# A change to a kernel

A Trainium2 kernel in raw Bass. Each change is traced through the code before it is run; then its result is given, and at the end why.

## The inputs

From the reference program:

~~~python
kernel_name = 'mk_prb_d1_jaxref_r4_b4ee80'
~~~

The reference program's inputs, by name, type and shape:

~~~text
L0_attn_x: float32 [2, 2048, 256]
L0_attn_Wq: float32 [256, 256]
L0_attn_Wk: float32 [256, 256]
L0_attn_Wv: float32 [256, 256]
L0_attn_Wo: float32 [256, 256]
L0_attn_bo: float32 [256]
L0_ffn_router_w: float32 [8, 256]
L0_ffn_expert_w1: float32 [8, 1024, 256]
L0_ffn_expert_w2: float32 [8, 256, 1024]
~~~

## The kernel

This version passes the check below. Parts that the changes do not touch are left out, as marked.

~~~python
from contextlib import ExitStack
import concourse.bass as bass
from concourse import mybir
ALU = mybir.AluOpType
ACT = mybir.ActivationFunctionType
F32 = mybir.dt.float32
F16 = mybir.dt.float16
I32 = mybir.dt.int32
AX = mybir.AxisListType.X
P = 128
B, SEQ, D = 2, 2048, 256
TOK = B * SEQ
NT = TOK // P
NW = SEQ // P
HEADS, LH, DH = 16, 4, 16
GD = (HEADS - LH) * DH
LD = LH * DH
KC = D // P
E, F, TOPK = 8, 1024, 2
FC = F // P
G = 2 * P
NPAIR, NSING = TOK * TOPK // G, E - 1
NG = NPAIR + NSING
NB = 2 * NPAIR + NSING
HB = NB + NB % 2
CH = 6
XIN = max(D + E, CH * HB // 2)
# ... lines 28 to 33 left out
CQ, CK, CR, CV = 0, GD, 2 * GD, 2 * GD + E
NTOKC = CV + D
GA, GB = 128, 64
CTX = 1 + GA + GB + 1
CB = 1 + GA
VL = 2 * LD
VC = VL + CTX
# ... lines 41 to 44 left out
def block_kernel(nc, x, wq, wk, wv, wo, bo, rwt, w1c, w2c, out):
    with ExitStack() as ctx:
        def sb(name, shape, dt=F32):
            return ctx.enter_context(nc.sbuf_tensor(name, shape, dt))
        def sem(name):
            return ctx.enter_context(nc.semaphore(name))
        def pair(name, shape, dt=F32):
            return [sb(f"{name}{b}", shape, dt) for b in range(2)]
        xn_rows = nc.dram_tensor("xn_rows", (TOK + 1, D + E), F32).ap()
        w1h, w1l = sb("w1h", [P, E * KC * F], F16), sb("w1l", [P, E * KC * F], F16)
        w2h, w2l = sb("w2h", [P, E * FC * D], F16), sb("w2l", [P, E * FC * D], F16)
        stage = pair("stage", [P, F])
        wtok = [sb(f"wtok{n}", [P, KC, NTOKC], F16) for n in "hl"]
        wqk = [sb(f"wqk{n}", [P, KC, 2, LH, 2, DH], F16) for n in "hl"]
        wout = [sb(f"wout{n}", [P, 3, D], F16) for n in "hl"]
        wide_row, low_bit = sb("wide_row", [P, 1]), sb("low_bit", [P, 1])
        ident = sb("ident", [P, P])
        causal = sb("causal", [P, 3 * P])
        ctx_mask = sb("ctx_mask", [P, CTX])
        bias = sb("bias", [P, D])
        minus_half = sb("minus_half", [P, 1])
        ident16 = sb("ident16", [P, P], F16)
        xin, xb = pair("xin", [P, XIN]), pair("xb", [P, D])
        tables = sb("tables", [P, 2 * D])
        rows = pair("rows", [P, D + E])
        stats = pair("stats", [P, 6])
        mv, veps, rstd = sb("mv", [P, NT, 2]), sb("veps", [P, NT]), sb("rstd", [P, NT])
        xlast = pair("xlast", [P, 2 * D], F16)
        low_row = sb("low_row", [P, LH + 1])
# ... lines 74 to 87 stand in the diff
        ath, atl = pair("ath", [P, 3 * P], F16), pair("atl", [P, 3 * P], F16)
        bank = [ctx.enter_context(nc.psum_tensor(f"bank{n}", [P, 512], F32)) for n in range(8)]
        def view(t, off, *shape, dt=F32):
            n = 1
            for m in shape:
# ... lines 93 to 109 left out
        for name, shape, dt in (("m1", (NT,), F32), ("m2", (NT,), F32), ("pm", (NT,), F32), ("ed", (NT,), F32),
                                ("dn", (NT,), F32), ("g1", (NT,), F32), ("g2", (NT,), F32),
                                ("rk", (TOPK, NT), F32), ("ri", (TOPK, NT), I32), ("rp", (TOPK, NT), I32),
                                ("pos", (TOPK, NT), F32), ("blk", (TOPK, NT), F32), ("order", (E,), F32),
                                ("one", (E,), F32), ("pcol", (1,), F32), ("tok", (NT,), F32), ("jiota", (NG,), F32),
# ... lines 115 to 118 left out
            sm[name] = view(small, c0, *shape, dt=dt)
            c0 += n if dt is not F16 else (n + 1) // 2
        got_w, got_r, got_c = sem("got_w"), sem("got_r"), sem("got_c")
        pool_first, pool_const, zeroed, padded = sem("pool_first"), sem("pool_const"), sem("zeroed"), sem("padded")
        w_hi, w_lo, low_in, low_done = sem("w_hi"), sem("w_lo"), sem("low_in"), sem("low_done")
# ... lines 124 to 137 stand in the diff
        wsrc = {"q": ss[:, 0:2, :], "k": ss[:, 2:4, :], "v": spare[0][:, 0:2, :]}
        osrc = view(pt, 0, 3, D)
        rsrc = qs[0][:, 0:KC * E].rearrange("p (k e) -> p k e", k=KC)
        zero_rows = kt[0][:].rearrange("p a n -> p (a n)").bitcast(F32)
        half = E * KC * F // 2
# ... lines 143 to 145 left out
        def turned_x(t):
            if t >= NT - 2:
# ... lines 148 to 157 left out
        jobs = [(lambda n: wtok[n][:, :, CQ:CQ + GD], wsrc["q"][:, :, LD:D]),
                (lambda n: wtok[n][:, :, CK:CK + GD], wsrc["k"][:, :, LD:D]),
# ... lines 160 to 168 left out
        class Step:
            def __init__(self, eng, t):
                self.eng, self.t, self.b = eng, t, t % 2
            def has(self, off):
                return 0 <= self.t + off < NT
# ... lines 174 to 176 left out
            def row(self, off):
                return (self.t + off) % 2
            def window(self, off):
                return (self.t + off) // 2
            def odd(self, off):
                return (self.t + off) // 2 % 2
            def own(self, off):
                return slice(self.odd(off) * P, (self.odd(off) + 1) * P)
            def first_row(self, off):
                return (self.row(off) * NW + self.window(off)) * P
            def wait(self, semaphore, off):
                if self.t + off + 1 > 0:
                    self.eng.wait_ge(semaphore, self.t + off + 1)
            def wait_dma(self, semaphores, off):
                if self.window(off) >= 0:
                    self.eng.wait_ge(semaphores[self.row(off)], 16 * (self.window(off) + 1))
        def steps(eng, emit):
            for t in range(NT + 3):
                emit(Step(eng, t))
        def three(pe, dst, lhs, rhs, chunks):
            terms = [(k, a, c) for k in chunks for a, c in ((0, 0), (0, 1), (1, 0))]
            for n, (k, a, c) in enumerate(terms):
                ins = pe.matmul(dst, lhs(a, k), rhs(c, k), start=(n == 0), stop=(n == len(terms) - 1))
            return ins
# ... lines 201 to 214 stand in the diff
        oh1, oh2 = picked[:, 0], picked[:, 1]
        def part_of(t, off, *shape, dt=F32):
            n = 1
            for m in shape:
                n *= m
# ... lines 220 to 225 left out
        prod, rank, step_up = part_of(temp_a, 0, TOPK, NT, E), part_of(temp_a, 2 * TE, NT, E), part_of(temp_a, 3 * TE, NT, E)
        incl, reset = part_of(temp_b, 0, E, NT), part_of(temp_b, TE, E, NT)
        both, wide = part_of(temp_b, 2 * TE, NT, E, dt=F16), part_of(temp_b, 3 * TE, NT, E)
        small_e = [part_of(sm["te"], n * E, E, dt=I32 if n < 4 else F32) for n in range(15)]
        counts, blocks_i, pairs_i, odd_i, pairs, odd, pairs_to, odd_to, first_a, first_2, last_2, split_at, single, over, jump = \
            small_e
        hot_pos = [part_of(view(spare[0], m * (CH * P // 2), CH * P // 2), 0, CH, P, dt=F16) for m in range(2)]
        hot_blk = [part_of(xin[m], 0, CH, HB, dt=F16) for m in range(2)]
# ... lines 234 to 237 left out
        scores = part_of(temp_a, 0, NT, E)
        routed = sem("routed")
        gate_exp, counted, mapped = sem("gate_exp"), sem("counted"), sem("mapped")
        both_in, gates_in, reset_in, offs_in = sem("both_in"), sem("gates_in"), sem("reset_in"), sem("offs_in")
        wide_in, wide_stored, experts_in = sem("wide_in"), sem("wide_stored"), sem("experts_in")
        hot_in, summed, scanned = sem("hot_in"), sem("summed"), sem("scanned")
        slots_in, slots_known = sem("slots_in"), sem("slots_known")
        gathered = [sem(f"gathered{m}") for m in range(2)]
# ... lines 246 to 253 left out
        def route_gates(pool):
# ... lines 255 to 258 left out
            pool.tensor_tensor(wide, wide, rest, ALU.add).then_inc(wide_in, 1)
# ... lines 260 to 279 left out
        def columns_in(i):
            return min(CH, NT * TOPK - i * CH)
        def route_table(pe, i):
            last = columns_in(i) - 1
            pe.wait_ge(hot_in, CH * i + last + 1)
            for c in range(last + 1):
                ins = pe.matmul(b_out[:, i % 2 * P:i % 2 * P + NB], hot_pos[i % 2][:, c, :], hot_blk[i % 2][:, c, 0:NB],
                                start=(c == 0), stop=(c == last))
            ins.then_inc(mapped, 1)
        done = [0]
        def then(dve, ins):
            done[0] += 1
            ins.then_inc(routed, 1)
            dve.wait_ge(routed, done[0])
        def per_token(ap):
            return ap.unsqueeze(2).to_broadcast([P, NT, E])
        def per_expert(ap):
            return ap.unsqueeze(1).to_broadcast([P, NT, E])
# ... lines 298 to 303 left out
        def route_scores(dve):
            dve.wait_ge(s["sc_ps"], NT)
            dve.wait_ge(s["rl_in"], NT)
# ... lines 307 to 309 left out
        def route_second(dve):
            then(dve, dve.scalar_tensor_tensor(out=rest, in0=oh1, scalar=-BIG, in1=scores, op0=ALU.mult, op1=ALU.add))
            pick(dve, rest, sm["m2"], oh2)
            all_rows_stored(dve)
            dve.tensor_tensor(both, oh1, oh2, ALU.add).then_inc(both_in, 1)
            dve.tensor_tensor(sm["dn"], sm["m2"], sm["m1"], ALU.subtract).then_inc(gate_exp, 1)
        def route_scan(dve):
            dve.wait_ge(reset_in, 2)
            dve.wait_ge(counted, 1)
            dve.tensor_tensor_scan(incl.rearrange("p e t -> p (e t)"), reset.rearrange("p e t -> p (e t)"),
                                   b_totals, 0.0, ALU.mult, ALU.add).then_inc(scanned, 1)
        def route_weights(dve):
            dve.wait_ge(gate_exp, 2)
            then(dve, dve.tensor_scalar(sm["m1"], sm["ed"], 1.0, None, ALU.add))
            then(dve, dve.reciprocal(sm["g1"], sm["m1"]))
            dve.tensor_tensor(sm["g2"], sm["ed"], sm["g1"], ALU.mult).then_inc(gates_in, 1)
        def route_rank(dve):
            dve.wait_ge(scanned, 1)
            dve.wait_ge(counted, 2)
            then(dve, dve.tensor_tensor(rank, b_ranks.rearrange("p (t e) -> p t e", e=E), incl.rearrange("p e t -> p t e"),
                                        ALU.add))
        def route_blocks(dve):
            then(dve, dve.tensor_scalar(counts, incl[:, :, NT - 1], float(P - 1), None, ALU.add))
# ... lines 333 to 336 left out
            then(dve, dve.tensor_copy(odd, odd_i))
            then(dve, dve.tensor_tensor_scan(pairs_to, sm["one"], pairs, 0.0, ALU.mult, ALU.add))
            then(dve, dve.tensor_tensor_scan(odd_to, sm["one"], odd, 0.0, ALU.mult, ALU.add))
# ... lines 340 to 342 left out
            then(dve, dve.tensor_scalar(over, last_2[:, E - 1:E].to_broadcast([P, E]), float(2 * NPAIR), -1.0, ALU.max, ALU.add))
            then(dve, dve.tensor_tensor(single, over, odd_to, ALU.add))
            then(dve, dve.tensor_scalar(over, single, float(NB), None, ALU.is_equal))
            then(dve, dve.tensor_scalar(jump, last_2[:, E - 1:E].to_broadcast([P, E]), float(NB), None, ALU.subtract))
            then(dve, dve.tensor_tensor(over, over, jump, ALU.mult))
            then(dve, dve.tensor_tensor(single, single, over, ALU.add))
            then(dve, dve.tensor_scalar(split_at, pairs, float(G), None, ALU.mult))
            then(dve, dve.tensor_tensor(jump, single, last_2, ALU.subtract))
            ins = dve.tensor_scalar(jump, jump, float(P), None, ALU.mult).then_inc(offs_in, 1)
            dve.wait_ge(offs_in, 1)
        def route_slots(dve):
            then(dve, dve.tensor_tensor(step_up, rank, per_expert(split_at), ALU.is_ge))
            then(dve, dve.tensor_tensor(step_up, step_up, per_expert(jump), ALU.mult))
            then(dve, dve.scalar_tensor_tensor(out=rank, in0=per_expert(first_a), scalar=float(G), in1=rank,
                                               op0=ALU.mult, op1=ALU.add))
            then(dve, dve.tensor_tensor(rank, rank, step_up, ALU.add))
            then(dve, dve.tensor_tensor(prod, picked, rank.unsqueeze(1).to_broadcast([P, TOPK, NT, E]), ALU.mult))
            then(dve, dve.tensor_reduce(sm["rk"], prod, AX, ALU.add))
# ... lines 361 to 363 left out
            ins = dve.tensor_tensor(sm["blk"], sm["rk"], sm["pos"], ALU.subtract).then_inc(slots_known, 1)
            dve.wait_ge(slots_known, 1)
        def route_onehots(dve, i, first, many):
            dve.wait_ge(wide_in, 3)
            for c in range(first, min(first + many, columns_in(i))):
                k, tile = (i * CH + c) // NT, (i * CH + c) % NT
                dve.tensor_scalar(hot_pos[i % 2][:, c, :], sm["piota"], sm["pos"][:, k, tile:tile + 1], None, ALU.is_equal)
                dve.tensor_scalar(hot_blk[i % 2][:, c, :], sm["biota"], sm["blk"][:, k, tile:tile + 1],
                                  sm["tok"][:, tile:tile + 1], ALU.is_equal, ALU.mult).then_inc(hot_in, 1)
        def route_sum(dve, i):
            dve.wait_ge(mapped, i + 1)
            table = b_out[:, i % 2 * P:i % 2 * P + NB]
            if i == 0:
                dve.tensor_copy(tv, table).then_inc(summed, 1)
            else:
                dve.wait_ge(summed, i)
                dve.tensor_tensor(tv, tv, table, ALU.add).then_inc(summed, 1)
        def route_rows(dve):
            dve.wait_ge(summed, BATCHES)
            dve.tensor_scalar(slot_from, tv, float(HALF), None, ALU.add).then_inc(slots_in, 1)
        def route_targets(dve):
            then(dve, dve.tensor_scalar(ta, tv, 0.0, sm["pcol"], ALU.is_equal, ALU.mult))
            then(dve, dve.scalar_tensor_tensor(out=tv, in0=tv, scalar=0.0, in1=tv, op0=ALU.is_le, op1=ALU.add))
            then(dve, dve.scalar_tensor_tensor(out=slot_to, in0=tv, scalar=float(HALF - 1), in1=ta,
                                               op0=ALU.add, op1=ALU.add))
        def route_experts(dve):
            dve.wait_ge(s["stage_lo"], NT)
# ... lines 391 to 404 left out
        FQ = FC // 4
# ... lines 406 to 415 left out
        e = {n: sem("e_" + n) for n in names}
        scattered = [sem(f"scattered{m}") for m in range(2)]
        turned = [sem(f"turned{m}") for m in range(2)]
# ... lines 419 to 456 left out
            def wait(semaphore):
                eng.wait_ge(semaphore, value)
                eng.reg_add(value, value, 1)
            return wait
        with nc.Block() as block:
            @block.sync
            def _(sp):
# ... lines 464 to 466 left out
                def load_weights(t, off):
                    m, w = t.row(off), (w1c, w2c)[t.row(off)]
# ... lines 469 to 475 left out
                def step(t):
                    if t.has(-3):
                        b = t.row(-3)
                        t.wait(s["res_in"], -3)
                        sp.dma_start(out[DS(t.first_row(-3), P), :], res[b][:]).then_inc(res_stored[b], 16)
                    if t.has(-1):
                        b = t.row(-1)
# ... lines 483 to 494 left out
                    if t.t == HOT + 1:
                        store_gates()
                    if t.t in (NT - 1, NT):
                        turn_early(t.t - NT + 1)
# ... lines 499 to 511 left out
                def turn_early(n):
                    sp.wait_ge(s["stage_lo"], NT - 1)
# ... lines 514 to 526 left out
                sp.dma_start(osrc[:, 0, :], wo[LD:LD + GA, :]).then_inc(got_w, 16)
                for c in range(2):
                    sp.dma_start(osrc[c * GB:(c + 1) * GB, 1, :], wo[LD + GA:D, :]).then_inc(got_w, 16)
# ... lines 530 to 544 left out
            def _(pool):
# ... lines 546 to 554 left out
                def constants():
# ... lines 556 to 558 left out
                    pool.memset(ctx_mask[:], 1.0).then_inc(pool_const, 1)
# ... lines 560 to 569 left out
                    for c0, width in ((1, GA), (CB, GB)):
                        v = ctx_mask[:, c0:c0 + width].rearrange("p (h e) -> p h e", e=DH)
# ... lines 572 to 582 left out
                    for b in range(2):
                        pool.memset(raw[b][:, 0, :], 0.0).then_inc(raw_zero, 1)
# ... lines 585 to 595 left out
                    for half_ in range(2):
                        pool.iota(sm["tok"][:, half_ * NT // 2:(half_ + 1) * NT // 2], pattern=[[P, NT // 2]],
# ... lines 598 to 601 left out
                def rstd_of(q):
                    t = 2 * q
                    pool.wait_ge(s["veps_in"], t + 2)
                    pool.tensor_tensor(rstd[:, t:t + 2], veps[:, t:t + 2], minus_half[:].to_broadcast([P, 2]), ALU.pow)\
# ... lines 606 to 615 left out
                def step(t):
                    if t.has(-1):
                        b = t.row(-1)
                        t.wait(s["kexp_in"], -1)
                        pool.tensor_tensor(ke[b][:, 0:GD], ke[b][:, 0:GD], krelu[b][:], ALU.add).then_inc(s["ke_in"], 1)
                    if t.early(0):
                        rstd_of(t.early(0)[0] // 2)
                    if t.has(-2):
                        b = t.row(-2)
                        t.wait_dma(xb_loaded, -2)
                        pool.tensor_tensor(xb[b][:], xb[b][:], bias[:], ALU.add).then_inc(s["xb_in"], 1)
                    for u in t.early(1):
                        lower_half(u)
                    if t.has(0):
                        m = t.row(0)
                        hi, lo = ((w1h, w1l), (w2h, w2l))[m]
                        t.wait(s["stage_hi"], 0)
                        pool.tensor_scalar(stage[m][:], stage[m][:], WS, 1.0, ALU.mult, ALU.mult).then_inc(s["stage_up"], 1)
# ... lines 634 to 641 stand in the diff
                        t.wait(s["loch_in"], -2)
                        t.wait(s["pr_ps"], -4)
                        pool.tensor_tensor(atl[b][:, 2 * P:3 * P], attn[b][:, 0:P], ath[b][:, 2 * P:3 * P],
                                           ALU.subtract).then_inc(s["locl_in"], 1)
                    if t.has(0):
# ... lines 647 to 653 left out
                    if t.t == TABLE:
# ... lines 655 to 666 left out
                def scatter(i, m):
# ... lines 668 to 670 left out
                    for h in range(halves(i, m)):
# ... lines 672 to 676 left out
                        pool.indirect_dma_start(out=out, in_=yg[m][h][:], in_offset=None, compute_op=ALU.add,
# ... lines 678 to 687 left out
            def _(act):
# ... lines 689 to 697 left out
                for q in range(AHEAD):
                    if q == WEIGHTS_AT:
                        act.wait_ge(got_r, 16)
                        act.wait_ge(got_w, 16 * 14)
                        for dst, src in jobs:
                            act.activation(dst(0), src, ACT.Copy, scale=WS).then_inc(w_hi, 1)
                    for t in (2 * q, 2 * q + 1):
                        upper_half(t)
                    if q:
                        for t in (2 * q - 2, 2 * q - 1):
                            copy_turned(t, bank[t % 2])
                for t in (2 * AHEAD - 2, 2 * AHEAD - 1):
                    copy_turned(t, bank[t % 2])
# ... lines 711 to 714 left out
                def step(t):
                    if t.early(2):
                        copy_turned(t.early(2)[0], b_xnt)
                    if t.has(0):
                        b = t.row(0)
# ... lines 720 to 722 left out
                        if t.t == NW:
                            act.wait_ge(s["rl_in"], NT)
# ... lines 725 to 730 left out
                    if t.has(-2):
                        b = t.row(-2)
# ... lines 733 to 735 left out
                        act.activation(ath[b][:, 0:P], b_att[:, 0:P], ACT.Copy, scale=AS)
                        act.activation(attn[b][:, P:D], b_att[:, 3 * P:4 * P], ACT.Copy, scale=AS)
                        act.activation(ath[b][:, P:2 * P], b_att[:, P:2 * P], ACT.Copy,
                                       scale=wide_row[:]).then_inc(s["ath_in"], 1)
                    for half_ in range(2):
                        if t.has(-1):
                            b = t.row(-1)
                            t.wait(s[f"negmax{half_}"], -1)
                            t.wait(s["rrec_in"], -3)
                            for h in range(2 * half_, 2 * half_ + 2):
                                ins = act.activation(ss[:, h, :], ss[:, h, :], ACT.Exp, scale=-1.0,
                                                     bias=negmax[b][:, h:h + 1], accum_out=rsum[b][:, h:h + 1])
                            ins.then_inc(s[f"prob{half_}"], 1)
                        if half_ == 0 and t.early(2):
                            copy_turned(t.early(2)[1], b_xnt)
                    if t.has(-2):
                        b = t.row(-2)
# ... lines 753 to 755 left out
                    if t.has(0):
                        b = t.row(0)
                        t.wait(s["qk"], 0)
                        t.wait(s["qt_in"], -2)
                        act.activation(qm[b][:], b_xnt[:, D:D + P], ACT.Copy,
                                       scale=low_row[:, LH:LH + 1]).then_inc(s["qm_in"], 1)
                        t.wait(s["head3"], -2)
                        act.activation(kt[b][:, 0, t.own(0)], b_xnt[:, D + P:D + 2 * P], ACT.Copy,
                                       scale=QS * UN_XW).then_inc(s["kh_in"], 1)
                        t.wait(s["qsub_in"], 0)
                        act.activation(qs[b][:, 0:GD], qs[b][:, 0:GD], ACT.Exp, scale=UN_XW).then_inc(s["qexp_in"], 1)
                    if t.has(-1):
                        t.wait(s["pt_ps"], -1)
                        t.wait(s["att_ps"], -2)
                        act.activation(pt[:, 2:4, :, :], b_s[1][:].rearrange("p (h c n) -> p h c n", h=2, c=2),
                                       ACT.Copy).then_inc(s["ptb_in"], 1)
                        if t.t >= ACT_TURNS:
                            act.activation(pt[:, 0:2, :, :], b_s[0][:].rearrange("p (h c n) -> p h c n", h=2, c=2),
# ... lines 774 to 783 stand in the diff
                        act.activation(ke[b][:, 0:GD], ke[b][:, 0:GD], ACT.Exp, scale=-1.0).then_inc(s["kexp_in"], 1)
                        t.wait(s["att_ps"], -2)
                        t.wait(s["tok1"], 0)
                        v = val[b][t.odd(0)]
                        act.activation(v[:, 0:VL].rearrange("p (h c e) -> p h c e", h=LH, c=2),
                                       b_tok1[:, 0:LD].rearrange("p (h e) -> p h e", e=DH).unsqueeze(2)
                                       .to_broadcast([P, LH, 2, DH]), ACT.Copy, scale=UN_XW)
                        act.activation(v[:, VL + 1:VC - 1], b_tok1[:, LD:D], ACT.Copy,
                                       scale=UN_XW).then_inc(s["v_in"], 1)
# ... lines 793 to 821 left out
            def _(pe):
                def turn_x(t, at):
                    r = split_rows(t)
                    for k in range(2 * KC):
                        ins = pe.transpose(at[:, 0:D].bitcast(F16)[:, k * P:(k + 1) * P], r[:, k * P:(k + 1) * P], ident16[:])
                    ins.then_inc(s["xt_ps"], 1)
                def router_of(t):
                    pe.wait_ge(s["xt_in"], t + 1)
                    three(pe, b_out[:, place(t) * E:place(t) * E + E], halves_of(t), lambda c, k: wtok[c][:, k, CR:CR + E],
                          range(KC)).then_inc(s["sc_ps"], 1)
                pe.wait_ge(pool_first, 3)
                for t in range(2 * AHEAD):
# ... lines 834 to 836 left out
                    turn_x(t, bank[t % 2])
# ... lines 838 to 841 left out
                def scores_of(t, odd):
                    if t.has(-1):
                        b, c0 = t.row(-1), odd * 2 * P
                        for a in range(2):
                            for h in (odd, odd + 2):
                                if odd and a == 0:
                                    t.wait(s[f"head{h - 1}"], -1)
                                r = slice(32 * h, 32 * h + 32)
                                ins = pe.matmul(b_s[h // 2][:, c0:c0 + 2 * P], qt[b][r, :], kt[b][r, a, :],
# ... lines 851 to 862 stand in the diff
                        t.wait(s["atl_in"], -3)
                        t.wait(s["qgt_in"], -2)
                        t.wait(s["mask_in"], -2)
                        halves_ = [(slice(0, 64), state[b][:, 0, :]), (slice(64, P), state[b][:, 1, :])]
                        for r, st in halves_:
                            pe.matmul(b_att[r, 0:P], qgt[b][:, 0, r], st[:, 1:CB], start=True, stop=True)
                        for r, st in halves_:
                            ins = pe.matmul(b_att[r, P:2 * P], qgt[b][:, 1, r],
                                            st[:, CB:CB + GB].unsqueeze(1).to_broadcast([P, 2, GB]),
                                            start=True, stop=True)
                        ins.then_inc(s["lin_ps"], 1)
                    t.wait(s["res_in"], -4)
                    for u in t.early(3):
# ... lines 876 to 883 stand in the diff
                        t.wait(s["locl_in"], -3)
                        at = (ath[b], atl[b])
                        terms = [(0, 0, 0), (0, 0, 1), (0, 1, 0), (1, 1, 0), (1, 1, 1), (2, 1, 0), (2, 1, 1)]
                        for n, (k, a, c) in enumerate(terms):
                            ins = pe.matmul(b_out[:, D:2 * D], at[a][:, k * P:(k + 1) * P], wout[c][:, k, :],
                                            start=(n == 0), stop=(n == len(terms) - 1))
                        ins.then_inc(s["pr_ps"], 1)
                    if t.has(-1):
                        t.wait(s["kt_in"], -1)
                    if t.early(2):
                        pe.wait_ge(s["rl_in"], t.early(2)[0] + 1)
                        turn_x(t.early(2)[0], b_xnt)
                    if t.has(-2):
                        t.wait(s["ptb_in"], -2)
                        t.wait(s["pta_in"], -2)
                    scores_of(t, 0)
                    if t.has(-2):
                        b = t.row(-2)
                        t.wait(s["lrow_in"], -2)
                        for a in range(2):
                            for h in range(LH):
                                r = slice(32 * h, 32 * h + 32)
                                pe.matmul(b_att[r, 2 * P:3 * P], val[b][a][:, r], pt[:, h, a, :],
                                          start=(a == 0), stop=(a == 1))
                        for g in range(2):
                            pe.transpose(b_att[:, g * P:(g + 1) * P], lrow[:, g * P:(g + 1) * P], ident[:])
                        t.wait(s["rrec_in"], -2)
                        for h in range(LH):
                            ins = pe.matmul(b_att[32 * h:32 * h + 32, 3 * P:4 * P],
                                            rrec[b][:, h:h + 1].to_broadcast([P, 32]), ident[:], start=True, stop=True)
                        ins.then_inc(s["att_ps"], 1)
                    scores_of(t, 1)
                    if t.early(2):
                        pe.wait_ge(s["rl_in"], t.early(2)[1] + 1)
                        pe.wait_ge(s["xt_in"], t.early(2)[0] + 1)
                        turn_x(t.early(2)[1], b_xnt)
                    if t.has(-1):
                        b = t.row(-1)
                        t.wait(s["qexp_in"], -1)
                        t.wait(s["qgt_in"], -2)
                        t.wait(s["v_in"], -1)
                        for g in range(2):
                            ins = pe.transpose(b_qgt[:, g * P:(g + 1) * P], qs[b][:, g * P:(g + 1) * P], ident[:])
# ... lines 927 to 935 stand in the diff
                        lhs = halves_of(t.t)
                        three(pe, b_tok0[:, 0:CR], lhs, lambda c, k: wtok[c][:, k, 0:CR],
                              range(KC)).then_inc(s["tok0"], 1)
                        if t.early(2):
                            pe.wait_ge(s["xt_in"], t.early(2)[1] + 1)
                        if t.t == TOTALS:
                            route_totals(pe)
                        for m in range(2):
                            ins = three(pe, b_xnt[:, D + m * P:D + (m + 1) * P],
# ... lines 945 to 953 stand in the diff
                            for h in range(2 * half_, 2 * half_ + 2):
                                for c in range(2):
                                    c0 = (h % 2) * 2 * P + c * P
                                    ins = pe.transpose(b_s[half_][:, c0:c0 + P], ss[:, h, c * P:(c + 1) * P], ident[:])
# ... lines 958 to 964 stand in the diff
                for n in ("h0", "h1", "h2", "h3", "y_ps0", "y_ps1"):
                    pe.sem_inc(e[n], 2)
                def first(i, m, ahead):
                    if beyond(i, m, ahead):
                        return
# ... lines 970 to 973 left out
                    for f in range(FC):
                        if f % FQ == 0:
                            pe.wait_ge(e[f"hid{f // FQ}"], upto(i, m, ahead - 1))
                        ins = three(pe, bH[f // FQ][:, f % FQ * G:f % FQ * G + cols],
                                    lambda a, c: (w1h, w1l)[a][:, DS(which * (KC * F) + (c * F + f * P), P)],
                                    lambda a, c: xt[a][:, c, 0:cols], range(KC))
                        if f % FQ == FQ - 1:
                            ins.then_inc(e[f"h{f // FQ}"], 1)
                def second(i, m):
                    which = pe.value_load(expert_of[0:1, DS(2 * i + m, 1)], min_val=0, max_val=E - 1)
                    for h in range(halves(i, m)):
                        pe.wait_ge(e[f"y_in{h}"], upto_half(i, m, -1, h))
                        for f in range(FC):
                            if h == 0 and f % FQ == 0:
                                pe.wait_ge(e[f"hl{f // FQ}"], upto(i, m))
                            for a, c in ((0, 0), (0, 1), (1, 0)):
                                ins = pe.matmul(bY[h][:, 0:D], (hh, hl)[a][:, f, h * P:(h + 1) * P],
                                                (w2h, w2l)[c][:, DS(which * (FC * D) + f * D, D)],
                                                start=(f == a == c == 0), stop=(f == FC - 1 and a == 1))
                        ins.then_inc(e[f"y_ps{h}"], 1)
                def both_layers(i, m):
                    first(i, m, 1)
# ... lines 996 to 1002 stand in the diff
                groups(pe, both_layers)
            @block.vector
            def _(dve):
                def spread(ap, n):
                    return ap.unsqueeze(len(ap.shape)).to_broadcast([*ap.shape, n])
# ... lines 1008 to 1014 left out
                def guarded(t, n):
                    dve.wait_ge(s["aggregated"], t + n)
                    dve.tensor_scalar(veps[:, t:t + n], mv[:, t:t + n, 1], 1 / XS ** 2, 1e-5 / XS ** 2, ALU.mult, ALU.add)\
# ... lines 1018 to 1030 left out
                for q in range(AHEAD):
# ... lines 1032 to 1035 left out
                    if q == WEIGHTS_AT:
                        for c, (dst, src) in enumerate(jobs):
                            dve.wait_ge(w_hi, c + 1)
                            dve.scalar_tensor_tensor(out=dst(1), in0=src, scalar=WS, in1=dst(0),
# ... lines 1040 to 1042 left out
                for b in range(2):
                    if b:
                        dve.memset(kt[b][:], 0.0)
                    dve.memset(val[b][1][:, 0:VL], 0.0)
                    dve.memset(ke[b][:, GD:D], 0.0)
# ... lines 1048 to 1053 stand in the diff
                dve.wait_ge(w_lo, len(jobs))
                for b in range(2):
                    dve.memset(qs[b][:, GD:D], 0.0)
                dve.tensor_scalar(low_bit[:], low_row[:, LH:LH + 1], -1 / (QS * UN_XW), None, ALU.mult)\
                   .then_inc(low_done, 1)
                dve.wait_ge(padded, 48)
                def masked(t, half_):
                    t.wait(s[f"head{2 * half_ + 1}"], -1)
                    mask = causal[:, 0:2 * P] if t.odd(-1) else causal[:, P:3 * P]
                    for h in (2 * half_, 2 * half_ + 1):
                        c0 = (h % 2) * 2 * P
                        ins = dve.tensor_tensor_reduce(ss[:, h, :], b_s[half_][:, c0:c0 + 2 * P], mask,
                                                       DH ** -0.5 / QS ** 2, BIG, ALU.add, ALU.min,
                                                       negmax[t.row(-1)][:, h:h + 1])
                    ins.then_inc(s[f"negmax{half_}"], 1)
                def step(t):
                    if t.has(-2):
                        b = t.row(-2)
                        t.wait(s["lin_ps"], -2)
# ... lines 1073 to 1088 stand in the diff
                        if t.t == COPIED:
# ... lines 1090 to 1097 stand in the diff
                                                 op0=ALU.mult, op1=ALU.add).then_inc(s["res_in"], 1)
                    if t.t == TABLE:
                        route_rows(dve)
# ... lines 1101 to 1107 stand in the diff
                    if t.has(-1):
                        masked(t, 1)
                    if t.has(-2):
                        b = t.row(-2)
                        t.wait(s["ath_in"], -2)
                        dve.tensor_tensor(attn[b][:, 0:P], b_att[:, 2 * P:3 * P], attn[b][:, P:D],
                                          ALU.mult).then_inc(s["latt_in"], 1)
                        dve.scalar_tensor_tensor(out=atl[b][:, 0:2 * P], in0=b_att[:, 0:2 * P], scalar=AS,
                                                 in1=ath[b][:, 0:2 * P], op0=ALU.mult,
# ... lines 1117 to 1132 stand in the diff
                        dve.tensor_reduce(qmax[b][:], heads(b_tok0[:, CQ:CQ + GD]), AX, ALU.max).then_inc(s["qmax_in"], 1)
                    if t.has(-1):
                        b = t.row(-1)
                        t.wait(s["rden_in"], -1)
                        dve.tensor_tensor(qgt[b][:].rearrange("p g (u n) -> p g u n", u=2),
                                          b_qgt.rearrange("p (g u n) -> p g u n", g=2, u=2),
                                          spread(rden[b][:], P // 2), ALU.mult).then_inc(s["qgt_in"], 1)
                    if t.has(0):
                        b = t.row(0)
                        t.wait(s["qmax_in"], 0)
                        t.wait(s["qgt_ps"], -2)
                        dve.tensor_tensor(heads(qs[b][:, 0:GD]), heads(b_tok0[:, CQ:CQ + GD]), spread(qmax[b][:], DH),
                                          ALU.subtract).then_inc(s["qsub_in"], 1)
                    if t.t == 2:
                        t.wait(s["negmax1"], -1)
                        dve.memset(causal[:, 2 * P:3 * P], 0.0).then_inc(opened, 1)
                        dve.wait_ge(opened, 1)
                    if t.has(0):
                        b = t.row(0)
# ... lines 1152 to 1154 left out
                        t.wait(s["head3"], -2)
                        dve.scalar_tensor_tensor(out=qt[b][:], in0=b_xnt[:, D:D + P], scalar=-QS * UN_XW, in1=qm[b][:],
                                                 op0=ALU.mult, op1=ALU.subtract).then_inc(s["qt_in"], 1)
                        dve.scalar_tensor_tensor(out=kt[b][:, 1, t.own(0)], in0=b_xnt[:, D + P:D + 2 * P],
                                                 scalar=QS * UN_XW, in1=kt[b][:, 0, t.own(0)],
                                                 op0=ALU.mult, op1=ALU.subtract).then_inc(s["kt_in"], 1)
                    if t.has(-1) and t.t < ACT_TURNS:
                        t.wait(s["pt_ps"], -1)
                        t.wait(s["att_ps"], -2)
                        dve.tensor_copy(pt[:, 0:2, :, :], b_s[0][:].rearrange("p (h c n) -> p h c n", h=2, c=2))\
                           .then_inc(s["pta_in"], 1)
                    if t.has(0):
                        b = t.row(0)
                        t.wait(s["qexp_in"], 0)
                        dve.tensor_reduce(qsum[b][:], heads(qs[b][:, 0:GD]), AX, ALU.add).then_inc(s["qsum_in"], 1)
                        t.wait(s["qsum_in"], 0)
                        dve.reciprocal(qrec[b][:, 0:12], qsum[b][:])
                        dve.reciprocal(qrec[b][:, 12:16], qsum[b][:, 8:12]).then_inc(s["qrec_in"], 1)
                    if t.has(-1):
                        b = t.row(-1)
                        t.wait(s["prob1"], -1)
                        t.wait(s["att_ps"], -3)
                        dve.reciprocal(rrec[b][:], rsum[b][:]).then_inc(s["rrec_in"], 1)
# ... lines 1178 to 1185 left out
                    if t.t == TABLE:
                        route_targets(dve)
                    if t.t == NT:
# ... lines 1189 to 1201 left out
                def gates_of(i, m, ahead):
# ... lines 1203 to 1208 left out
                    for h in range(cols):
                        ins = dve.tensor_tensor(sel[:, h, :], xg[n][h][:, D:D + E],
                                                ehot[:, DS(2 * i + m + ahead, 1), :].rearrange("p a e -> p (a e)"),
                                                ALU.mult)
                    ins.then_inc(e["sel_in"], 1)
                    wait_sel(e["sel_in"])
                    dve.tensor_reduce(slot_gate[:, DS(columns(i, m, ahead), cols)], sel[:, 0:cols, :], AX, ALU.add)\
# ... lines 1216 to 1232 left out
                dve.wait_ge(s["qgt_ps"], NT)
                dve.wait_ge(s["loch_in"], NT)
                dve.wait_ge(s["locl_in"], NT)
# ... lines 1236 to 1268 left out
~~~

## The check

Each version is built for the chip and then run in the instruction-level simulator with its race detector on. The run must end, and the outputs must be finite and agree with the reference within bounds. A version can fail by a data race, a semaphore race, a deadlock, NaN or inf, wrong values, a read of memory that it has not written, or a refusal by the build. The simulator fills memory that was never written with NaN and refuses most reads of bytes that still belong to an earlier tile.

## Change 1, to the kernel above

~~~diff
--- before.py
+++ after.py
@@ -74,14 +74,14 @@
         qm, qt, kt = pair("qm", [P, P], F16), pair("qt", [P, P], F16), pair("kt", [P, 2, 2 * P], F16)
         val = [pair(f"val{b}_", [P, VC]) for b in range(2)]
         qmax, qsum, qrec = pair("qmax", [P, 12]), pair("qsum", [P, 12]), pair("qrec", [P, 16])
-        qs, krelu, ke = pair("qs", [P, D]), pair("krelu", [P, GD]), pair("ke", [P, D])
+        qs, krelu, ke = pair("qs", [P, D]), 2 * [sb("krelu", [P, GD])], pair("ke", [P, D])
         ss, pt = sb("ss", [P, LH, 2 * P]), sb("pt", [P, LH, 2, P])
         spare = pair("spare", [P, LH, 2 * P])
         negmax, rsum, rrec = pair("negmax", [P, LH]), pair("rsum", [P, LH]), pair("rrec", [P, LH])
-        state = pair("state", [P, 2, CTX])
-        raw = pair("raw", [P, 2, CTX])
+        state = 2 * [sb("state", [P, 2, CTX])]
+        raw = pair("raw", [P, 4, CTX])
         rden = pair("rden", [P, 2, 2])
-        qgt = pair("qgt", [P, 2, P])
+        qgt = 2 * [sb("qgt", [P, 2, P])]
         attn, res = pair("attn", [P, D]), pair("res", [P, D])
         lrow = sb("lrow", [P, D])
         rows_from, rows_to = pair("rows_from", [P, 2], I32), pair("rows_to", [P, 2], I32)
@@ -124,14 +124,14 @@
         names = ("stats_in aggregated veps_in rstd_in xs_in rh_in rl_in xt_ps xt_in sc_ps xb_in tok0 qk tok1 "
                  "qm_in kh_in qt_in kt_in "
                  "v_in kneg_in kexp_in qmax_in qsub_in qexp_in tok0_read qsum_in qrec_in ke_in qgt_ps "
-                 "head0 head1 head2 head3 negmax0 negmax1 prob0 prob1 pt_ps pta_in ptb_in ctx0_ps ctx1_ps state0_in state1_in mask_in "
+                 "head0 head1 head2 head3 negmax0 negmax1 prob0 prob1 pt_ps pta_in ptb_in ctx_ps state1_in state2_in mask_in "
                  "lin_ps lrow_in rden_in qgt_in att_ps rrec_in latt_in ath_in atl_in loch_in locl_in pr_ps res_in "
                  "stage_up stage_hi stage_lo").split()
         opened, tri_zero = sem("opened"), sem("tri_zero")
         s = {n: sem(n) for n in names}
         x_loaded = [sem(f"x_loaded{n}") for n in range(SLOTS)]
         rows_stored = [sem(f"rows_stored{n}") for n in range(SLOTS)]
-        raw_zero = sem("raw_zero")
+        raw_zero, begun = sem("raw_zero"), sem("begun")
         res_stored = [sem(f"res_stored{b}") for b in range(2)]
         xb_loaded = [sem(f"xb_loaded{b}") for b in range(2)]
         w_loaded = [sem(f"w_loaded{b}") for b in range(2)]
@@ -201,14 +201,14 @@
         def halves_of(t):
             xt = turned_x(t)
             return lambda a, k: xt[:, a * D + k * P:a * D + (k + 1) * P]
-        b_xnt, b_tok0, b_tok1, b_s, b_state, b_att, b_out = bank[0], bank[1], bank[2], bank[3:5], bank[5], bank[6], bank[7]
-        b_qgt = b_tok1[:, D:2 * D]
+        b_xnt, b_tok0, b_tok1, b_s, b_ctx, b_att, b_out = bank[0], bank[1], bank[2], bank[3:5], bank[5], bank[6], bank[7]
+        b_qgt = b_ctx[:, 0:D]
         TE = NT * E
         BATCHES = -(-NT * TOPK // CH)
         SCORED = PAIRS - 1 - AHEAD + 3
         ACT_TURNS = SCORED
         COPIED, TOTALS, RANKS, HOT = SCORED, SCORED + 1, SCORED + 2, SCORED + 3
-        TABLE = HOT + 1 + BATCHES
+        TABLE = HOT + BATCHES
         b_scores, b_ranks, b_totals = b_out[:, 0:TE], b_out[:, 0:TE], b_xnt[:, 0:TE]
         eq, rest = view(spare[0], 0, NT, E), view(spare[0], 3 * TE, NT, E)
         picked = view(spare[0], TE, TOPK, NT, E)
@@ -634,8 +634,9 @@
                     if t.has(-1):
                         b = t.row(-1)
                         t.wait(s["state1_in"], -1)
-                        t.wait(s["lin_ps"], -3)
-                        pool.tensor_tensor(state[b][:], raw[b][:], ctx_mask[:].unsqueeze(1).to_broadcast([P, 2, CTX]),
+                        t.wait(s["lin_ps"], -2)
+                        n = 2 * t.odd(-1)
+                        pool.tensor_tensor(state[b][:], raw[b][:, n:n + 2, :], ctx_mask[:].unsqueeze(1).to_broadcast([P, 2, CTX]),
                                            ALU.mult).then_inc(s["mask_in"], 1)
                     if t.has(-2):
                         b = t.row(-2)
@@ -774,10 +775,10 @@
                                            ACT.Copy).then_inc(s["pta_in"], 1)
                     if t.has(0):
                         b = t.row(0)
-                        t.wait(s["ctx1_ps"], min(-2, NT - 3 - t.t))
+                        t.wait(s["ctx_ps"], -2)
                         act.activation(ke[b][:, 0:GD], b_tok0[:, CK:CK + GD], ACT.Relu, scale=-UN_XW)\
                             .then_inc(s["kneg_in"], 1)
-                        t.wait(s["ke_in"], -2)
+                        t.wait(s["ke_in"], -1)
                         act.activation(krelu[b][:], b_tok0[:, CK:CK + GD], ACT.Relu, scale=UN_XW)\
                             .then_inc(s["tok0_read"], 1)
                         t.wait(s["kneg_in"], 0)
@@ -851,12 +852,6 @@
                                                 start=(a == 0), stop=(a == 1))
                                 if a == 1:
                                     ins.then_inc(s[f"head{h}"], 1)
-                def add_to_state(t, u):
-                    b, v, r = t.row(-1), val[t.row(-1)][t.odd(-1)], slice(u * 64, u * 64 + 64)
-                    dst = b_state[:, b * CTX:(b + 1) * CTX]
-                    pe.matmul(dst[:, 0:CB], ke[b][r, 0:GA], v[r, VL:VL + CB], start=True, stop=True)
-                    pe.matmul(dst[:, CB:CTX], ke[b][r, GA:2 * GA], v[r, VL + CB:VC], start=True, stop=True)\
-                        .then_inc(s[f"ctx{u}_ps"], 1)
                 def step(t):
                     if t.has(-2):
                         b = t.row(-2)
@@ -876,8 +871,8 @@
                         router_of(u)
                     if t.t == RANKS:
                         route_ranks(pe)
-                    if HOT + 1 < t.t <= TABLE:
-                        route_table(pe, t.t - HOT - 2)
+                    if HOT < t.t <= TABLE:
+                        route_table(pe, t.t - HOT - 1)
                     if t.has(-3):
                         b = t.row(-3)
                         t.wait(s["atl_in"], -3)
@@ -927,9 +922,15 @@
                         ins.then_inc(s["qgt_ps"], 1)
                         t.wait(s["ke_in"], -1)
                         t.wait(s["state1_in"], -2)
-                        if t.has(0):
-                            t.wait(s["state0_in"], 0)
-                        add_to_state(t, 0)
+                        t.wait(s["state2_in"], -2)
+                        v = val[b][t.odd(-1)]
+                        parts = [(slice(0, 64), b_ctx[:, D:D + CTX]), (slice(64, P), b_tok1[:, D:D + CTX])]
+                        for r, dst in parts:
+                            pe.matmul(dst[:, 0:CB], ke[b][r, 0:GA], v[r, VL:VL + CB], start=True, stop=True)
+                        for r, dst in parts:
+                            ins = pe.matmul(dst[:, CB:CTX], ke[b][r, GA:2 * GA], v[r, VL + CB:VC],
+                                            start=True, stop=True)
+                        ins.then_inc(s["ctx_ps"], 1)
                     if t.has(0):
                         b = t.row(0)
                         t.wait(s["tok0_read"], -1)
@@ -945,9 +946,6 @@
                                         lambda a, k: wqk[a][:, k, m, :, :, :].rearrange("p h c e -> p (h c e)"),
                                         lambda c, k: lhs(c, k), range(KC))
                         ins.then_inc(s["qk"], 1)
-                    if t.has(-1) and t.has(1):
-                        t.wait(s["state1_in"], -1)
-                        add_to_state(t, 1)
                     if t.has(-1):
                         for half_ in range(2):
                             t.wait(s[f"prob{half_}"], -1)
@@ -958,7 +956,7 @@
                         ins.then_inc(s["pt_ps"], 1)
                     if t.has(0):
                         t.wait(s["v_in"], -1)
-                        t.wait(s["qgt_in"], -1)
+                        t.wait(s["state2_in"], -1)
                         three(pe, b_tok1[:, 0:D], lhs, lambda c, k: wtok[c][:, k, CV:NTOKC],
                               range(KC)).then_inc(s["tok1"], 1)
                 steps(pe, step)
@@ -996,7 +994,7 @@
                     second(i, m)
                 pe.wait_ge(experts_in, 1)
                 pe.wait_ge(s["stage_lo"], NT)
-                for n in ("tok0_read", "qsub_in", "v_in", "state1_in", "pta_in", "ptb_in", "qgt_in", "atl_in",
+                for n in ("tok0_read", "qsub_in", "v_in", "state1_in", "state2_in", "pta_in", "ptb_in", "qgt_in", "atl_in",
                           "latt_in"):
                     pe.wait_ge(s[n], NT)
                 first(0, 0, 0)
@@ -1048,6 +1046,9 @@
                     for odd in range(2):
                         dve.memset(val[b][odd][:, VL:VL + 1], 1.0)
                         dve.memset(val[b][odd][:, VC - 1:VC], 1.0)
+                dve.wait_ge(raw_zero, 2)
+                for b in range(2):
+                    dve.memset(raw[b][:, 0, 0:CTX:CTX - 1], 1e-6).then_inc(begun, 1)
                 dve.wait_ge(pool_const, CONSTANTS)
                 dve.tensor_reduce(low_row[:, LH:LH + 1], low_row[:, 0:LH], AX, ALU.add).then_inc(low_in, 1)
                 dve.wait_ge(low_in, 1)
@@ -1073,16 +1074,8 @@
                         t.wait(s["att_ps"], -3)
                         dve.tensor_tensor(heads(lrow[:]), heads(b_att[:, 0:D]), spread(qrec[b][:], DH), ALU.mult)\
                            .then_inc(s["lrow_in"], 1)
-                    if t.has(0):
-                        b = t.row(0)
-                        if t.t < 2:
-                            dve.wait_ge(raw_zero, 2)
-                            dve.memset(raw[b][:, 0, 0:CTX:CTX - 1], 1e-6).then_inc(s["state0_in"], 1)
-                        else:
-                            t.wait(s["ctx1_ps"], -2)
-                            t.wait(s["mask_in"], -2)
-                            dve.tensor_tensor(raw[b][:, 0, :], b_state[:, b * CTX:(b + 1) * CTX], raw[b][:, 1, :], ALU.add)\
-                               .then_inc(s["state0_in"], 1)
+                    if HOT <= t.t < HOT + BATCHES:
+                        route_onehots(dve, t.t - HOT, 0, 3)
                     if t.has(-3):
                         b = t.row(-3)
                         t.wait(s["pr_ps"], -3)
@@ -1090,8 +1083,8 @@
                             route_scores(dve)
                         if t.t == RANKS:
                             route_rank(dve)
-                        if HOT + 1 < t.t <= TABLE:
-                            route_sum(dve, t.t - HOT - 2)
+                        if HOT < t.t <= TABLE:
+                            route_sum(dve, t.t - HOT - 1)
                         t.wait(s["xb_in"], -3)
                         t.wait_dma(res_stored, -5)
                         dve.scalar_tensor_tensor(out=res[b][:], in0=b_out[:, D:2 * D], scalar=UN_AW, in1=xb[b][:],
@@ -1101,7 +1094,7 @@
                     if t.early(0):
                         begin(t.early(0)[0] // 2)
                     if HOT <= t.t < HOT + BATCHES:
-                        route_onehots(dve, t.t - HOT, 0, 3)
+                        route_onehots(dve, t.t - HOT, 3, CH)
                     if t.has(-1):
                         t.wait(s["pt_ps"], -2)
                         masked(t, 0)
@@ -1117,16 +1110,21 @@
                                                  op1=ALU.subtract).then_inc(s["atl_in"], 1)
                     if t.has(-1):
                         b = t.row(-1)
-                        t.wait(s["ctx0_ps"], -1)
-                        dve.tensor_tensor(raw[b][:, 1, :], b_state[:, b * CTX:(b + 1) * CTX], raw[b][:, 0, :], ALU.add)\
+                        t.wait(s["ctx_ps"], -1)
+                        n = 2 * t.odd(-1)
+                        t.wait(s["state2_in"], -3)
+                        if t.t == 1:
+                            dve.wait_ge(begun, 2)
+                        dve.tensor_tensor(raw[b][:, n + 1, :], b_ctx[:, D:D + CTX], raw[b][:, n, :], ALU.add)\
                            .then_inc(s["state1_in"], 1)
                         t.wait(s["state1_in"], -1)
-                        dve.reciprocal(rden[b][:].rearrange("p g u -> p u g"), raw[b][:, :, 0:CTX:CTX - 1])\
+                        t.wait(s["mask_in"], -3)
+                        dve.tensor_tensor(raw[b][:, (n + 2) % 4, :], b_tok1[:, D:D + CTX], raw[b][:, n + 1, :], ALU.add)\
+                           .then_inc(s["state2_in"], 1)
+                        dve.reciprocal(rden[b][:].rearrange("p g u -> p u g"), raw[b][:, n:n + 2, 0:CTX:CTX - 1])\
                            .then_inc(s["rden_in"], 1)
                     for u in t.early(0):
                         scaled(u)
-                    if HOT <= t.t < HOT + BATCHES:
-                        route_onehots(dve, t.t - HOT, 3, CH)
                     if t.has(0):
                         b = t.row(0)
                         t.wait(s["tok0"], 0)
~~~

### Trace

1. Hunks in order.
 - `krelu`, `state`, `qgt` become one buffer under two indices; `raw` grows to 4 rows.
 - Semaphores `ctx0_ps`, `ctx1_ps`, `state0_in` go; `ctx_ps`, `state2_in`, `begun` arrive.
 - Bank 5 is `b_ctx` and holds `b_qgt` in 0:256; `TABLE` drops by one.
 - Pool masks two of four `raw` rows and waits `lin_ps` at -2. ACT waits `ctx_ps` -2 and `ke_in` -1.
 - PE: `add_to_state` is replaced by four matmuls into banks 5 and 2; tables run one step earlier; tok1 waits `state2_in` -1; the expert prologue waits `state2_in`.
 - DVE: 1e-6 memsets move to setup, one-hots move earlier, the two state adds sit together.

2. Space and shapes, bytes per partition: krelu -768, state -1552, raw +3104, qgt -1024, net -240. CTX = 194, so columns 256:450 lie inside a 512-word bank. The semaphore count is unchanged (three out, three in). Both adds have one PSUM input, and Pool's mask reads SBUF only. All are legal.

3. Does the four-row rotation compute the old recurrence? Token u = t-1, b = u%2, n = 2*(u//2%2).
 - t=1: n=0; row 1 = first half + row 0, row 2 = second half + row 1.
 - t=3: same b, n=2; it reads row 2, writes rows 3 and 0.
 - t=5: n=0 reads row 0.
 The masked pair n:n+2 is the state before each half, as before. The last trip, t=32, writes one unused row. Row 0 starts from Pool's zero memset plus 1e-6 at columns 0 and 193, ordered by `dve.wait_ge(raw_zero, 2)` and read after `begun` reaches 2 at t=1. The values agree.

4. Can a `raw` row be overwritten while Pool reads it? Row (n+2)%4 was in the mask of token t-3; `t.wait(s["mask_in"], -3)` demands t-2, covering tokens 0..t-3. Row n+1 was masked for token t-5, covered by the previous trip's wait. Pool's own read of row n+1 waits `state1_in` -1; row n came from token t-3's second add, and DVE waited `state2_in` -3 before issuing the add that raises `state1_in`. `rden` reads row n+1 after the `state1_in` -1 wait. Every access is bounded.

5. Single `state`: Pool at step t writes token t-1 after `lin_ps` >= t-1, meaning tokens through t-2 are consumed. PE reads token t-2 after `mask_in` >= t-1. The two alternate strictly.

6. Single `qgt`: DVE writes token t-1 late in step t. Is token t-2 already read? The step begins with `t.wait(s["lin_ps"], -2)`, value t-1, which says so. At t=1 no earlier token exists.

7. Single `krelu`: ACT at step t waits `ke_in` >= t, so Pool has read token t-1. Could that wait cycle? Pool's add for t-1 opens its step t and needs `kexp_in` -1 from ACT's step t-1. PE itself waits `ke_in` -1 before tok0 of token t, and ACT's preceding `qsub_in` 0 wait already needs that tok0. The stronger wait is already implied. `ke[b]` was last read for token t-2; `ctx_ps` -2 covers it, including its `val` slice.

8. Bank 5. PE transposes token t-1 into 0:256 before its `state1_in` -2 wait. Is DVE still reading columns 256:450 for t-2? The transpose waits `qgt_in` -2; DVE produces that after waiting `rden_in`, itself after `state1_in` was waited. Then the context matmuls write the bank while `b_qgt` holds data: DVE reads `b_qgt` only after `ctx_ps` -1, so no collision. `start=True` clears bits only, and the transposed data is not accumulated further, so it survives.

9. Bank 2. Context matmuls follow `v_in` -1, so ACT has finished tok1 of t-1, and `state2_in` -2. Tok1 of t follows `state2_in` -1, so DVE has finished its second add. ACT reads tok1 later still. The dropped `qgt_in` -1 protected `b_qgt` in this bank, which has moved away.

10. Row tiles: K partitions 0..63 write bank 5, and 64..127 write bank 2. The Trainium skill's PSUM page calls different row tiles in one bank a collision; here the banks differ. The second matmul of each part reuses the same row tile and bank. `ctx_ps` rides on the last matmul; the TensorE page says matmuls complete in program order, so it covers all four and the transposes.

11. Deadlock among the new waits: DVE `ctx_ps` -1 needs PE's `ke_in` -1 (start of Pool step t), `v_in` -1 and step t-1 state adds. DVE `mask_in` -3 needs Pool step t-2, whose `lin_ps` wait is for token t-4. PE `state2_in` -1 needs `ctx_ps` and that mask. Each edge leads to earlier work. At the end `ctx_ps` and `state2_in` reach NT=32, satisfying the expert prologue.

12. Routing: 64 columns, CH=6, BATCHES=11. DVE fills batch i at step HOT+i; PE maps i at HOT+1+i, and TABLE=HOT+11 gives i=10, `hot_in` 64. Reuse of hot half i%2 needs `mapped` >= i-1: `route_sum(i-2)` at step HOT+i-1 waits exactly that. The split ranges 0..2 and 3..5 still cover all columns; the last batch gives 0..2 and 3.

13. Bank 7: PE's `res_in` -4 precedes `route_table`; DVE's step t-1 sum comes before that `res_in`. DVE's sum at step t waits `pr_ps` -3, after the table matmuls. At TABLE, `route_rows` waits `summed` 11, after the last sum of the same step. The lines crossed by the moved one-hots are all printed and write neither `picked` nor `rank`.

14. Does the early one-hot wait on `wide_in` 3 cycle? The call sites in Pool are left out. The former call also stood before `state1_in` of that step; the crossed work is the res block and `begin`. No cycle appears in the printed lines.

15. Setup: DVE now waits `raw_zero` before `pool_const`. Some Pool lines ahead of the memsets are left out; nothing printed makes Pool wait for later DVE work there. Aliases in left-out lines and Pool's TABLE block stay unseen.

16. Weighing: no fault is found. The riskiest new access is the `b_qgt` transpose in bank 5 beside DVE's context read, closed by PE's `t.wait(s["qgt_in"], -2)`. The remaining doubt is over the unseen setup order and aliases. The forecast is a pass.

Verdict before the run: it passes the check (chance of passing: 84 in 100).

### Result

The version passed the check. It also gave the right result on a Trainium2 chip.

## Why change 1 passed

A near version failed with a data race:

~~~text
RaceCondition: Single-core race (core 0)
WRITE(spare0) without proper synchronization with prior op READ(spare0) which is PE instruction #1597, but this WRITE is only synchronized with PE instructions through #1596.
Prior Instruction I-5295 :  PE Matmult wait:S[hot_in]>=6 out=[dt.float32@bank7_set:[[512, 128], [1, 71]]] in=[dt.float16@xin0_set:[[528, 128], [1, 71]], dt.float16@spare0_set:[[2048, 128], [1, 128]]] start_tensor_calc=True stop_tensor_calc=False tile_size=(128, 128) tile_position=(0, 0) 
[cut]
~~~

From that version to this one:

~~~diff
--- before.py
+++ after.py
@@ -209,5 +209,5 @@
         ACT_TURNS = SCORED
         COPIED, TOTALS, RANKS, HOT = SCORED, SCORED + 1, SCORED + 2, SCORED + 3
-        TABLE = HOT + 1 + BATCHES
+        TABLE = HOT + BATCHES
         b_scores, b_ranks, b_totals = b_out[:, 0:TE], b_out[:, 0:TE], b_xnt[:, 0:TE]
         eq, rest = view(spare[0], 0, NT, E), view(spare[0], 3 * TE, NT, E)
@@ -872,6 +872,6 @@
                     if t.t == RANKS:
                         route_ranks(pe)
-                    if HOT + 1 < t.t <= TABLE:
-                        route_table(pe, t.t - HOT - 2)
+                    if HOT < t.t <= TABLE:
+                        route_table(pe, t.t - HOT - 1)
                     if t.has(-3):
                         b = t.row(-3)
@@ -1084,6 +1084,6 @@
                         if t.t == RANKS:
                             route_rank(dve)
-                        if HOT + 1 < t.t <= TABLE:
-                            route_sum(dve, t.t - HOT - 2)
+                        if HOT < t.t <= TABLE:
+                            route_sum(dve, t.t - HOT - 1)
                         t.wait(s["xb_in"], -3)
                         t.wait_dma(res_stored, -5)
~~~

The easiest break is reuse of the two one-hot halves. DVE now calls `route_onehots(dve, t.t - HOT, 0, 3)` ahead of the res block holding `route_sum`. Batch 2 at step HOT+2 overwrites half 0, which PE's table 0 reads. With `if HOT < t.t <= TABLE:`, table 0 and sum 0 run at HOT+1, where DVE's `dve.wait_ge(mapped, i + 1)` demands 1. DVE has therefore waited for those matmuls before HOT+2. In general batch i follows `route_sum(i-2)`, one step earlier, with `mapped` >= i-1.

The near version had `HOT + 1 < t.t`, so table 0 and sum 0 fell at HOT+2, and the early one-hots wrote half 0 before that sum's wait. Its message names a PE matmul waiting `S[hot_in]>=6` and reading `xin0` and `spare0`: that is table 0. The message gives the write's buffer, `spare0`, but the part shown does not name its instruction; by the code it is likely batch 2's first `hot_pos` write. The old kernel kept the same late table, but its one-hots stood after `route_sum` in the step, which protected them. `TABLE = HOT + BATCHES` keeps 11 trips.

The deciding rule comes from the code's wait order and the message: a write must be ordered after the completion of the other engine's earlier read of those bytes, here by DVE's wait on `mapped`.

The trace in hindsight. The forecast was right. Step 12 decided it: half reuse, 64 columns, 11 batches and `hot_in` 64 all recount. Step 14 is false in "the crossed work is the res block and `begin`": the second call, columns 3 to 5, also crossed both `masked` halves, the `atl` work, the state adds and `scaled`, and had stood after `state1_in`. Step 13 is false in "are all printed": the bodies of `begin` and `scaled` are not. Steps 14 and 15 rested partly on left-out Pool and setup lines; the pass settles that no cycle or race arose there in the simulator, and the chip's result was right. Step 16 named the bank 5 transpose as riskiest; the near run exposed the one-hot halves, which step 12 had closed.

To carry over. When a producer that refills a double buffer is moved earlier in a pipelined step, recount which step holds the wait on the buffer's last reader; that wait must now be passed before the moved write, so reader and wait may have to move a step earlier too.
